# A change to a kernel

A Trainium2 kernel in raw Bass. Each change is traced through the code before it is run; then its result is given, and at the end why.

## The inputs

From the reference program:

~~~python
kernel_name = 'mk_seq_postln_d2_jaxref_r8_36e66a'
~~~

The reference program's inputs, by name, type and shape:

~~~text
L0_attn_x: float32 [4, 512, 512]
L0_attn_Wqkv: float32 [512, 384]
L0_attn_bqkv: float32 [384]
L0_attn_Wo: float32 [128, 512]
L0_attn_bo: float32 [512]
L0_ffn_gate_w: float32 [2048, 512]
L0_ffn_gate_scale: float32 [2048, 1]
L0_ffn_up_w: float32 [2048, 512]
L0_ffn_up_scale: float32 [2048, 1]
L0_ffn_down_w: float32 [512, 2048]
L0_ffn_down_scale: float32 [512, 1]
L1_attn_Wqkv: float32 [512, 384]
L1_attn_bqkv: float32 [384]
L1_attn_Wo: float32 [128, 512]
L1_attn_bo: float32 [512]
L1_ffn_w1: float32 [1376, 512]
L1_ffn_w2: float32 [1376, 512]
L1_ffn_w3: float32 [512, 1376]
~~~

## The kernel

This version passes the check below. Parts that the changes do not touch are left out, as marked.

~~~python
from contextlib import ExitStack
import numpy as np
import concourse.bass as bass
from concourse import mybir
F32 = mybir.dt.float32
F16 = mybir.dt.float16
BF16 = mybir.dt.bfloat16
F8 = mybir.dt.float8e4
I32 = mybir.dt.int32
ALU = mybir.AluOpType
ACT = mybir.ActivationFunctionType
AX = mybir.AxisListType
RMAX = bass.bass_isa.ReduceOp.max
P = 128
B, SEQ, H = 4, 512, 512
D = H // 4
KT = H // P
TT = SEQ // P
F0 = 2048
# ... lines 20 to 41 left out
BOUNDS = (NF4[:-1] + NF4[1:]) * np.float32(0.5)
STEPS = NF4[1:] - NF4[:-1]
NB = len(BOUNDS)
BIG = 2.0 ** 60
# ... lines 46 to 49 left out
def build(nc, io):
    ctx = ExitStack()
    with ctx:
        def sb(name, shape, dt=F32):
            return ctx.enter_context(nc.sbuf_tensor(name, shape, dt))
        def sem(name):
            return ctx.enter_context(nc.semaphore(name))
        def wait(eng, s, n):
            if not isinstance(n, int) or n > 0:
                eng.wait_ge(s, n)
        x_nat = sb("x_nat", [P, B * TT * H])
        xh = sb("xh", [P, KT, B * SEQ], F16)
        xl = sb("xl", [P, KT, B * SEQ], F16)
        reg_t = sb("reg_t", [P, 12288])
# ... lines 64 to 66 left out
        wqkv = sb("wqkv", [P, 1536])
# ... lines 68 to 81 left out
        asum = sb("asum", [P, 12])
        asum3 = sb("asum3", [P, 3])
        thr = sb("thr", [P, 3, 2])
        nmax = sb("nmax", [P, TT])
        rsum = sb("rsum", [P, TT])
        rinv = sb("rinv", [P, TT])
# ... lines 88 to 95 left out
        fac = sb("fac", [P, 12])
        def view(reg, lo, words, dt=F32):
            v = reg[:, lo:lo + words]
            return v if dt == F32 else v.bitcast(dt)
        tg = view(reg_t, 0, 4096, F16).rearrange("p (k f) -> p k f", k=KT)
# ... lines 101 to 107 stand in the diff
        hl1 = view(reg_t, 8448, 2816, F16).rearrange("p (k f) -> p k f", k=NT1)
        w12h = view(reg_a, 0, 5632, F16).rearrange("p (s f) -> p s f", f=P)
        w12l = view(reg_a, 5632, 5632, F16).rearrange("p (s f) -> p s f", f=P)
        xT = view(reg_a, 6144, 2048).rearrange("p (k f) -> p k f", k=KT)
        wraw1 = view(reg_a, 8192, 1536)
        raw2 = [view(reg_n, 2048 * i, 2048) for i in range(2)]
        nraw = view(reg_n, 0, STRIPE)
        nacc = view(reg_n, 1408, STRIPE)
        nrel = [view(reg_n, 2816 + 704 * i, 704, BF16) for i in range(2)]
        nhi = view(reg_n, 4224, 704, F16)
        nlo = view(reg_n, 4928, 704, F16)
        n3h = view(reg_n, 4224, NATW // 2, F16)
        n3l = view(reg_n, 4224 + NATW // 2, NATW // 2, F16)
        hring = view(reg_n, 5632, 1024, F16).rearrange("p (s f) -> p s f", s=4)
        lring = view(reg_n, 6656, 1024, F16).rearrange("p (s f) -> p s f", s=4)
        wq_h = view(wqkv, 0, 768, F16)
        wq_l = view(wqkv, 768, 768, F16)
# ... lines 125 to 136 left out
        bank = [ctx.enter_context(nc.psum_tensor(f"bank{i}", [P, 512], F32)) for i in range(8)]
        bank16 = [t[:, :].bitcast(F16) for t in bank]
        q_ps, k_ps, v_ps, o_ps = bank[0], bank[1], bank[2], bank[3]
        roll = bank[4:8]
        g_ps, u_ps = bank[0:2], bank[2:4]
        y_ps = bank[4:8]
        misc_ps = bank[3]
# ... lines 144 to 148 left out
        s_wraw1 = sem("s_wraw1")
        s_w1 = sem("s_w1")
        s_nraw = sem("s_nraw")
        s_out = sem("s_out")
# ... lines 153 to 158 stand in the diff
        v_rc = sem("v_rc")
        v_diag = sem("v_diag")
        v_sc1 = sem("v_sc1")
        v_init = sem("v_init")
        t_misc = sem("t_misc")
        v_misc = sem("v_misc")
        class AttnSems:
            def __init__(self, tag):
                self.q_mm = sem(tag + "_q_mm")
                self.k_mm = sem(tag + "_k_mm")
                self.v_mm = sem(tag + "_v_mm")
# ... lines 170 to 173 left out
                self.xt_mm = sem(tag + "_xt_mm")
                self.q_sb = sem(tag + "_q_sb")
                self.k_sb = sem(tag + "_k_sb")
                self.v_sb = sem(tag + "_v_sb")
                self.mx = sem(tag + "_mx")
                self.exp = sem(tag + "_exp")
# ... lines 180 to 184 left out
                self.ln = sem(tag + "_ln")
                self.xhi = sem(tag + "_xhi")
                self.xlo = sem(tag + "_xlo")
        class FfnSems:
            def __init__(self, tag):
# ... lines 190 to 192 left out
                self.xt_mm = sem(tag + "_xt_mm")
# ... lines 194 to 199 left out
                self.ln = sem(tag + "_ln")
                self.xb = sem(tag + "_xb")
                self.xcp = sem(tag + "_xcp")
                self.xhi = sem(tag + "_xhi")
                self.xlo = sem(tag + "_xlo")
# ... lines 205 to 212 left out
                self.tq_mm = sem(tag + "_tq_mm")
                self.tq_a = sem(tag + "_tq_a")
                self.tq_d = sem(tag + "_tq_d")
        at = [AttnSems(f"a{l}") for l in range(2)]
# ... lines 217 to 230 stand in the diff
                return io["w12n"][4 * m + c], STRIPE
            return io["tern"][m][c], 2048
        def tern_dst(m, c):
            return (tg, tu)[m][:, c, :] if m < 2 else td[:, 4 * c:4 * c + 4, :].rearrange("p k f -> p (k f)")
        def tern_mode(m):
            return {"saturate": False} if m == 2 else {}
        def chunk_wait(eng, n):
            eng.wait_ge(s_raw[n % 2], 16 * (n // 2 + 1))
        block = ctx.enter_context(nc.Block())
        @block.sync
        def _(sp):
            sp.dma_start(wqkv[:, :].rearrange("p (k f) -> p k f", k=KT), io["wqkv"][0]).then_inc(s_w0, 16)
            sp.dma_start(bcol[:, :, :], io["bcol"]).then_inc(s_const, 16)
            sp.dma_start(bv_bc[:, 0, :], io["bv"][0]).then_inc(s_const, 16)
            sp.dma_start(bv_bc[:, 1, :], io["bv"][1]).then_inc(s_const, 16)
            sp.dma_start(bo_bc[:, :], io["bo"][0]).then_inc(s_const, 16)
            sp.dma_start(wo[:, :], io["wo"][0]).then_inc(s_w0, 16)
# ... lines 248 to 268 stand in the diff
            sp.dma_start(bo_bc[:, :], io["bo"][1]).then_inc(s_w1, 16)
            def load_stripe(s):
                src = io["w12n"][s] if isinstance(s, int) else \
                    io["w12n"][bass.ds(s, 1), :, :].rearrange("a p f -> p (a f)")
                sp.dma_start(nraw, src).then_inc(s_nraw, 16)
            def copy_x(b):
                sp.wait_ge(ff[0].ln, b + 1)
                o = b * (TT * H)
                dst = x_nat[:, o:o + TT * H] if isinstance(b, int) else x_nat[:, bass.ds(o, TT * H)]
                sp.dma_start(dst, xs).then_inc(ff[0].xcp, 16)
            n_last = len(stream) - 1
            sp.wait_ge(v_raw, used_count(n_last))
            load_stripe(0)
            sp.wait_ge(nf.rel, NB)
            load_stripe(1)
            with sp.Fori(1, B) as b:
                sp.wait_ge(nf.rel, b * (2 * NB))
                load_stripe(b * 2)
                copy_x(b - 1)
                sp.wait_ge(nf.rel, b * (2 * NB) + NB)
                load_stripe(b * 2 + 1)
            def load_w3(c, dst, done):
                t, _, b0, nb = w3_part[c]
                sp.dma_start(dst[:, 0:nb * BLK], io["w3n"][t][:, b0 * BLK:(b0 + nb) * BLK]).then_inc(done, 16)
            sp.wait_ge(nf.rel, NSTR * NB)
            load_w3(2, am3[0], s_am3[0])
            sp.wait_ge(nf.dq, NSTR)
            load_w3(1, am3[1], s_am3[1])
            copy_x(B - 1)
            sp.wait_ge(v_am3, 2)
            load_w3(3, am3[1], s_am3[1])
            load_w3(0, am3[0], s_am3[0])
            for c in range(1, len(w3_part)):
                sp.wait_ge(n3.rel, c * NB)
                load_w3(c, nraw, s_nraw)
            with sp.Fori(0, B) as b:
                sp.wait_ge(ff[1].ln, b + 1)
                sp.dma_start(io["out"][bass.ds(b, 1), :, :, :].rearrange("a p t f -> p (a t) f"),
                             x_nat[:, bass.ds(b * (TT * H), TT * H)].rearrange("p (t f) -> p t f", t=TT)
                             ).then_inc(s_out, 16)
            sp.wait_ge(s_out, 16 * B)
        @block.gpsimd
        def _(pool):
            pool.memset(idf[:, :], 0.0).then_inc(p_init, 1)
            pool.memset(ones[:, :], 1.0).then_inc(p_init, 1)
            pool.wait_ge(p_init, 2)
            pool.affine_select(out=idf[:, :], in_=idf[:, :], compare_op=ALU.not_equal, fill=1.0, base=0,
                               pattern=[[-1, P]], channel_multiplier=1).then_inc(p_init, 1)
            pool.wait_ge(p_init, 3)
# ... lines 318 to 325 stand in the diff
                    v = x_nat[:, (b * TT + t) * H:(b * TT + t + 1) * H]
                    pool.tensor_tensor(v, v, bo_bc[:, :], ALU.add).then_inc(a.xb, 1)
            pool.wait_ge(s_const, 16 * 7)
# ... lines 329 to 334 stand in the diff
                pool.tensor_tensor(lring[:, j % 4, :], sring[:, j % 2, :], hring[:, j % 4, :],
                                   ALU.subtract).then_inc(f.lo, 1)
            def norm_stripe(s):
                pool.wait_ge(s_nraw, 16 * (s + 1))
                v = nraw.rearrange("p (b c) -> p b c", c=BLK)
                r = rc[:, bass.ds(s * SBLK, SBLK)].unsqueeze(2).to_broadcast([P, SBLK, BLK])
                pool.tensor_tensor(v, v, r, ALU.mult).then_inc(nf.xn, 1)
            def add_x(b):
                f = ff[0]
                pool.wait_ge(f.y_rd, 4 * b + 4)
                for t in range(TT):
                    off = (b * TT + t) * H
                    xn = x_nat[:, bass.ds(off, H)] if not isinstance(b, int) else x_nat[:, off:off + H]
# ... lines 348 to 357 left out
                        norm_stripe(2 * b + 1)
                    if j == 1 and not first:
                        add_x(b - 1)
            body(0, True)
# ... lines 362 to 368 stand in the diff
                if c == 0:
                    pool.wait_ge(v_rc, 2)
                else:
                    pool.wait_ge(s_nraw, 16 * (NSTR + c))
# ... lines 373 to 375 left out
                pool.tensor_tensor(v, v, r, ALU.mult).then_inc(n3.xn, 1)
            pool.wait_ge(s_w1, 32)
            pool.wait_ge(ff[0].xcp, 16 * B)
            for b in range(B):
                pool.wait_ge(ff[0].xlo, 4 * (b + 1))
# ... lines 381 to 383 left out
            def body1(b, first):
# ... lines 385 to 387 left out
                for j in range(NT1):
                    n = b * NT1 + j
                    pool.wait_ge(f.hi, n + 1)
                    pool.tensor_tensor(hl1[:, j, :], sring[:, j % 2, :],
                                       hh1[:, j, :], ALU.subtract).then_inc(f.lo, 1)
# ... lines 393 to 401 left out
        def _(act):
            def load_xT(b):
                act.dma_start(xT, io["xT"][b]).then_inc(s_xT, 16)
            load_xT(0)
            act.wait_ge(v_init, 2)
            def sum_abs(m):
                for c in range(4):
                    n = stream.index(("sum", m, c))
# ... lines 410 to 415 stand in the diff
                sc = SCALE if l == 0 else fac[:, 7:8]
                act.activation(u["qT"], q_ps[:, :], ACT.Identity, bias=bqs[:, l:l + 1], scale=sc).then_inc(a.q_sb, 1)
            def x_hi(a, kt, src, b):
                act.activation(xh[:, kt, bass.ds(b * SEQ, SEQ)] if not isinstance(b, int) else
                               xh[:, kt, b * SEQ:(b + 1) * SEQ], src[:, :], ACT.Copy, scale=XSCALE).then_inc(a.xhi, 1)
            def attention(l):
                a, u = at[l], bufs[l]
                q_evac(l, 0)
# ... lines 424 to 429 stand in the diff
                        wait(act, a.t_mm, 4 * b)
                        act.activation(u["pr"][:, t, :], roll[t][:, :], ACT.Exp, bias=nmax[:, t:t + 1],
# ... lines 432 to 460 stand in the diff
            def relus_w3(c, k0, n):
                w = w3_part[c][3] * BLK
                for k in range(k0, k0 + n):
# ... lines 464 to 468 left out
                    act.activation(nrel[m % 2][:, 0:w], nraw[:, 0:w], ACT.Relu, scale=BIG,
                                   bias=-BIG * float(BOUNDS[k])).then_inc(n3.rel, 1)
            def relu_a(b, i):
                k0 = sum(sum(p) for p in SHARE_A[:b]) + sum(SHARE_A[b][:i])
                relus_w3(0, k0, SHARE_A[b][i])
            def w3_hi(c):
# ... lines 475 to 477 left out
                if half == 0:
                    wait(act, n3.tq_mm, 8 * t)
# ... lines 480 to 486 left out
            def ffn0():
# ... lines 488 to 495 left out
                def body(b, first):
                    for j in range(NT0):
# ... lines 498 to 501 left out
                        wait(act, f.lo, n - 1 if not first or j >= 2 else 0)
                        act.activation(sring[:, j % 2, :], g_ps[j % 2][:, :], ACT.Silu,
                                       scale=g_sc[:, j:j + 1]).then_inc(f.silu, 1)
                        k0 = sum(SHARE[half][:j])
                        for k in range(k0, k0 + SHARE[half][j]):
# ... lines 507 to 511 left out
                            act.activation(nrel[(k + half) % 2], nraw, ACT.Relu, scale=BIG,
                                           bias=-BIG * float(BOUNDS[k])).then_inc(nf.rel, 1)
                        act.wait_ge(f.h, n + 1)
                        wait(act, f.d_mm, n - 3 if not first or j >= 4 else 0)
                        act.activation(hring[:, j % 4, :], sring[:, j % 2, :], ACT.Copy).then_inc(f.hi, 1)
                        if j == SPLIT or (j == 0 and not first):
                            sd = s - 1
                            act.wait_ge(nf.dq, sd + 1)
                            wait(act, f.tq_mm, 4 * sd if not (first and j == SPLIT) else 0)
# ... lines 521 to 525 left out
                        if j == 6 and not first:
                            for kt, pb in enumerate((g_ps[1], u_ps[1], g_ps[0], u_ps[0])):
                                act.wait_ge(f.xt_mm, 4 * (b - 1) + kt + 1)
# ... lines 529 to 536 left out
                for kt in range(KT):
                    act.wait_ge(f.xt_mm, 4 * (B - 1) + kt + 1)
                    x_hi(f, kt, y_ps[kt], B - 1)
            def ffn1():
                f = ff[1]
                def body(b, first):
                    for j in range(NT1):
# ... lines 544 to 547 left out
                        act.activation(sring[:, j % 2, :], g_ps[j % 2][:, :], ACT.Silu,
                                       scale=g1_sc[:, j:j + 1]).then_inc(f.silu, 1)
# ... lines 550 to 561 left out
                    if first:
                        relus_w3(2, sum(SHARE_F[1]), NB - sum(SHARE_F[1]))
# ... lines 564 to 571 left out
            attention(0)
            ffn0()
            attention(1)
# ... lines 575 to 592 stand in the diff
                    i = 0
                    for kt in range(KT):
                        for w, x, c0 in passes:
                            m = pe.matmul(ps[:, :], w[:, kt, part * D:(part + 1) * D], x[:, kt, c0:c0 + SEQ],
# ... lines 597 to 602 stand in the diff
                    for kt in range(KT):
                        for w, x, c0 in passes:
                            m = pe.matmul(v_ps[:, t * D:(t + 1) * D], x[:, kt, c0 + t * P:c0 + (t + 1) * P],
                                          w[:, kt, 2 * D:3 * D], start=(i == 0), stop=(i == np_ - 1))
                            i += 1
                m.then_inc(a.v_mm, 1)
            def transpose_x(src, done, banks, kts):
                for kt in kts:
                    for t in range(TT):
                        m = pe.transpose(banks[kt][:, t * P:(t + 1) * P], src[:, t * H + kt * P:t * H + (kt + 1) * P],
                                         idf[:, :])
# ... lines 614 to 620 stand in the diff
                    if l == 1 and b == 0:
                        pe.wait_ge(ff[0].xlo, 4 * B)
                    for t in range(TT):
                        wait(pe, a.y_rd, 4 * (b - 1) + t + 1)
# ... lines 625 to 633 stand in the diff
                        pe.wait_ge(v_diag, 1)
                        pe.wait_ge(a.o_sb, b)
                        for t in range(2):
# ... lines 637 to 658 stand in the diff
                        pe.wait_ge((a.pt_a, a.pt_d)[kt % 2], 2 * b + kt // 2 + 1)
# ... lines 660 to 667 stand in the diff
                for kt in range(KT):
                    transpose_x(x_nat[:, (B - 1) * TT * H:B * TT * H], a.xt_mm, roll, [kt])
            def ffn0():
                f = ff[0]
# ... lines 672 to 678 stand in the diff
                                          start=(j == 0 and part == 0), stop=(j == NT0 - 1 and part == 1))
                    m.then_inc(f.d_mm, 1)
                def tq(s, j, n, full):
                    e = (j + 1) % 2
                    pe.wait_ge(nf.lo, s + 1)
                    for i, (pb, src, s0, ns, used, d) in enumerate(
# ... lines 685 to 687 left out
                        for k in range(ns):
                            m = pe.transpose(pb[:, :].bitcast(F16)[:, k * P:(k + 1) * P],
                                             src[:, (s0 + k) * P:(s0 + k + 1) * P], idh[:, :])
                        m.then_inc(f.tq_mm, 1)
                def body(b, first):
                    c0 = b * SEQ
                    for j in range(NT0):
# ... lines 695 to 701 stand in the diff
                                pe.wait_ge(used, n - 1)
                            if j in (SPLIT + 3, SPLIT + 4):
                                pe.wait_ge(tqs, 2 * (2 * b) + j - SPLIT - 2)
                            if j in (3, 4) and not first:
                                pe.wait_ge(tqs, 2 * (2 * b - 1) + j - 2)
                            if j in (7, 8) and not first:
                                pe.wait_ge(f.xlo, 4 * (b - 1) + 2 * (j - 7) + k + 1)
                            i = 0
                            for kt in range(KT):
                                for x in (xh, xl):
                                    xv = x[:, kt, bass.ds(c0, SEQ)] if not first else x[:, kt, 0:SEQ]
# ... lines 713 to 716 left out
                        if j >= 2 or not first:
                            if j == 2:
                                if first:
                                    pe.wait_ge(at[0].xlo, 4 * B)
# ... lines 721 to 727 left out
                        if j == 6 and not first:
                            pe.wait_ge(f.ln, b)
# ... lines 730 to 739 left out
                pe.wait_ge(f.ln, B)
                transpose_x(xs, f.xt_mm, y_ps, range(KT))
            def ffn1():
                f = ff[1]
                def body(b, first):
                    c0 = b * SEQ
                    for j in range(NT1):
                        n = b * NT1 + j
                        if j == 0:
                            pe.wait_ge(at[1].xlo, 4 * (b + 1))
# ... lines 750 to 761 left out
                        if first and j == 7:
                            pe.wait_ge(at[1].xlo, 4 * B)
# ... lines 764 to 789 left out
                def transpose_w3(groups):
                    for i in groups:
# ... lines 792 to 794 left out
                        for part, (src, used) in enumerate(((n3h, n3.tq_a), (n3l, n3.tq_d))):
                            wait(pe, used, i - 1)
# ... lines 797 to 814 left out
        def _(dve):
            TS, TTo, STT = dve.tensor_scalar, dve.tensor_tensor, dve.scalar_tensor_tensor
            def pow2_of(out, src):
                TS(out, src, TINY, None, ALU.max)
                dve.drain()
                o = out.bitcast(I32)
                TS(o, o, 0x7F800000, None, ALU.bitwise_and)
                dve.drain()
            def inverse_pow2(out, p2, bits):
                m = TS(out.bitcast(I32), p2.bitcast(I32), -1.0, float((254 + bits) << 23), ALU.mult, ALU.add)
                dve.drain()
                return m
# ... lines 827 to 855 stand in the diff
                    dve.bn_stats(stats[:, t, :], src(t))
                dve.drain()
                for t in range(TT):
                    dve.bn_aggr(mv[:, t, :], stats[:, t, :])
                dve.drain()
            def ln_rsqrt():
                var, y, z = nv[:, 0, :], nv[:, 1, :], nv[:, 2, :]
                TS(var, mv[:, :, 1], EPS, None, ALU.add)
                dve.drain()
                TS(y.bitcast(I32), var.bitcast(I32), 1, None, ALU.logical_shift_right)
                dve.drain()
                TS(y.bitcast(I32), y.bitcast(I32), -1.0, float(0x5F3759DF), ALU.mult, ALU.add)
                dve.drain()
                for _ in range(3):
                    STT(out=z, in0=y, scalar=-0.5, in1=y, op0=ALU.mult, op1=ALU.mult)
                    dve.drain()
                    TTo(z, z, var, ALU.mult)
                    dve.drain()
                    STT(out=y, in0=z, scalar=1.5, in1=y, op0=ALU.add, op1=ALU.mult)
                    dve.drain()
            def ln_apply(src, dst, done):
                for t in range(TT):
                    m = TS(dst(t), src(t), mv[:, t, 0:1], nv[:, 1, t:t + 1], ALU.subtract, ALU.mult)
                m.then_inc(done, 1)
            def layernorm(src, dst, done):
                ln_stats(src)
                ln_rsqrt()
                ln_apply(src, dst, done)
            def x_lo(a, kt, src, b):
                c = slice(b * SEQ, (b + 1) * SEQ) if isinstance(b, int) else bass.ds(b * SEQ, SEQ)
                STT(out=xl[:, kt, c], in0=src[:, :], scalar=XSCALE, in1=xh[:, kt, c], op0=ALU.mult,
                    op1=ALU.subtract).then_inc(a.xlo, 1)
            def attention(l):
                a, u = at[l], bufs[l]
                def k_evac(b):
                    dve.wait_ge(a.k_mm, b + 1)
                    if l == 0:
                        TS(u["kT"], k_ps[:, :], bcol[:, 0, 1:2], None, ALU.add).then_inc(a.k_sb, 1)
                    else:
                        TS(u["kT"], k_ps[:, :], fac[:, 6:7], bcol[:, 1, 1:2], ALU.mult, ALU.add).then_inc(a.k_sb, 1)
                def v_evac(b):
                    dve.wait_ge(a.v_mm, b + 1)
                    wait(dve, a.o_mm, b)
                    out = u["v"].rearrange("p (t f) -> p t f", t=TT)
                    src = v_ps[:, :].rearrange("p (t f) -> p t f", t=TT)
                    bias = bv_bc[:, l, :].unsqueeze(1).to_broadcast([P, TT, D])
                    if l == 0:
                        TTo(out, src, bias, ALU.add).then_inc(a.v_sb, 1)
# ... lines 904 to 960 stand in the diff
            def stt(ph, k, w, slot, m):
                dve.wait_ge(ph.rel, m + 1)
                if k == 0:
                    TS(nacc[:, 0:w], nrel[slot][:, 0:w], float(STEPS[0]), float(NF4[0]), ALU.min,
                       ALU.add).then_inc(ph.stt, 1)
                else:
                    STT(out=nacc[:, 0:w], in0=nrel[slot][:, 0:w], scalar=float(STEPS[k]), in1=nacc[:, 0:w],
                        op0=ALU.min, op1=ALU.add).then_inc(ph.stt, 1)
                dve.drain()
            def dequant(ph, scales, nb):
                v = nacc[:, 0:nb * BLK].rearrange("p (b c) -> p b c", c=BLK)
                TTo(v, v, scales.unsqueeze(2).to_broadcast([P, nb, BLK]), ALU.mult).then_inc(ph.dq, 1)
            def ffn0():
                f = ff[0]
                def nf_lo(s):
                    dve.wait_ge(nf.hi, s + 1)
                    TTo(nlo, nacc, nhi, ALU.subtract).then_inc(nf.lo, 1)
                    dve.drain()
# ... lines 979 to 987 left out
                def scale_y(b):
                    dve.wait_ge(f.d_mm, NT0 * (b + 1))
                    for t in range(TT):
                        TTo(tile_of(t), y_ps[t][:, :], sc_bc[:, :], ALU.mult).then_inc(f.y_rd, 1)
                def body(b, first):
                    for j in range(NT0):
# ... lines 994 to 998 left out
                        STT(out=sring[:, j % 2, :], in0=u_ps[j % 2][:, :], scalar=u_sc[:, j:j + 1],
                            in1=sring[:, j % 2, :], op0=ALU.mult, op1=ALU.mult).then_inc(f.h, 1)
# ... lines 1001 to 1017 left out
                        if j == 9 and not first:
                            dve.wait_ge(f.xcp, b * 16)
                            dve.wait_ge(f.xt_mm, 4 * b)
# ... lines 1021 to 1027 left out
                        if j == 6 and not first:
                            for kt, pb in enumerate((g_ps[1], u_ps[1], g_ps[0], u_ps[0])):
                                dve.wait_ge(f.xhi, 4 * (b - 1) + kt + 1)
# ... lines 1031 to 1039 left out
                for kt in range(KT):
                    dve.wait_ge(f.xhi, 4 * (B - 1) + kt + 1)
# ... lines 1042 to 1053 left out
            def w3_lo(c):
# ... lines 1055 to 1057 left out
                TTo(n3l[:, cs:cs + w], nacc[:, 0:w], n3h[:, cs:cs + w], ALU.subtract).then_inc(n3.lo, 1)
                dve.drain()
# ... lines 1060 to 1065 left out
            def ffn1():
# ... lines 1067 to 1069 left out
                def residual(b):
# ... lines 1071 to 1075 left out
                    for t in range(TT):
                        tmp = ytmp[:, t * H:(t + 1) * H]
                        TTo(tmp, y_ps[t][:, :], sc_bc[:, :], ALU.mult).then_inc(f.y_rd, 1)
                    dve.drain()
# ... lines 1080 to 1082 left out
                    dve.drain()
                    layernorm(xv, xv, f.ln)
                    dve.drain()
                def body(b, first):
                    for j in range(NT1):
# ... lines 1088 to 1090 left out
                        STT(out=sring[:, j % 2, :], in0=u_ps[j % 2][:, :], scalar=u1_sc[:, j:j + 1],
                            in1=sring[:, j % 2, :], op0=ALU.mult, op1=ALU.mult).then_inc(f.h, 1)
# ... lines 1093 to 1119 left out
            def split_wqkv1():
                dve.wait_ge(p_red, 2)
                pow2_of(fac[:, 6:7], fac[:, 5:6])
                inverse_pow2(fac[:, 7:8], fac[:, 6:7], WBITS)
                dve.wait_ge(at[0].v_mm, B)
                TS(wraw1, wraw1, fac[:, 7:8], None, ALU.mult)
                dve.drain()
                dve.tensor_copy(wq_h, wraw1)
                dve.drain()
                TTo(wq_l, wraw1, wq_h, ALU.subtract)
                TS(fac[:, 6:7], fac[:, 6:7], 2.0 ** -(WBITS + XS_BITS), None, ALU.mult)
                dve.drain()
                TS(fac[:, 7:8], fac[:, 6:7], SCALE, None, ALU.mult)
            def block_scales(c0, nr, nb, r0):
# ... lines 1134 to 1137 left out
                dve.drain()
# ... lines 1139 to 1141 left out
                TTo(v, v, rinvp2[:, r0:r0 + nr].unsqueeze(2).to_broadcast([P, nr, nb]), ALU.mult).then_inc(v_rc, 1)
                dve.drain()
            def w3_scales():
                for slot, c in ((1, 1), (0, 2), (1, 3), (0, 0)):
# ... lines 1146 to 1148 left out
                    dve.tensor_reduce(am[:, k0:k0 + nb], am3[slot][:, 0:nb * BLK].rearrange("p (b c) -> p b c", c=BLK),
                                      AX.X, ALU.max, apply_absolute_value=True).then_inc(v_am3, 1)
                dve.drain()
                block_scales(8 * SBLK, 2, PBLK, 2 * NT1)
                dve.wait_ge(p_red, 3)
                TS(fac[:, 10:11], fac[:, 9:10], TINY, None, ALU.max)
                dve.drain()
                inverse_pow2(fac[:, 11:12], fac[:, 10:11], -5)
                TS(g1_sc[:, :], rp2[:, 0:NT1], 2.0 ** -(WBITS + XS_BITS), None, ALU.mult)
                TS(u1_sc[:, :], rp2[:, NT1:2 * NT1], 2.0 ** -(WBITS + XS_BITS), fac[:, 11:12], ALU.mult, ALU.mult)
                TS(rp2[:, 22:24], rp2[:, 22:24], fac[:, 10:11], 2.0 ** (5 - WBITS), ALU.mult, ALU.mult)
                dve.drain()
            def w3_diag():
                for t in range(2):
# ... lines 1163 to 1169 stand in the diff
                    m = dve.tensor_copy(dst[:, :, r, :], src)
                m.then_inc(v_sc1, 1)
            dve.memset(asum3[:, :], 0.0)
            dve.wait_ge(s_const, 16 * 7)
            TTo(tmp16[:, 0:NT0], g_sc[:, :], u_sc[:, :], ALU.mult)
            dve.drain()
# ... lines 1176 to 1183 stand in the diff
            TS(g_sc[:, :], g_sc[:, :], 1.0 / XSCALE, None, ALU.mult)
            TS(u_sc[:, :], u_sc[:, :], 1.0 / XSCALE, fac[:, 3:4], ALU.mult, ALU.mult)
# ... lines 1186 to 1194 stand in the diff
            dve.drain()
            dve.tensor_reduce(fac[:, 8:9], tmp16[:, 0:NT1], AX.X, ALU.max).then_inc(v_init, 1)
            ffn0()
            dve.memset(n3h[:, PAIR:NATW], 0.0)
            dve.memset(n3l[:, PAIR:NATW], 0.0)
            dve.drain()
# ... lines 1201 to 1204 left out
def kernel(**inputs):
# ... lines 1206 to 1240 left out
    io = {
# ... lines 1242 to 1254 left out
~~~

## The check

Each version is built for the chip and then run in the instruction-level simulator with its race detector on. The run must end, and the outputs must be finite and agree with the reference within bounds. A version can fail by a data race, a semaphore race, a deadlock, NaN or inf, wrong values, a read of memory that it has not written, or a refusal by the build. The simulator fills memory that was never written with NaN and refuses most reads of bytes that still belong to an earlier tile.

## Change 1, to the kernel above

~~~diff
--- before.py
+++ after.py
@@ -101,7 +101,7 @@
         tu = view(reg_t, 4096, 4096, F16).rearrange("p (k f) -> p k f", k=KT)
         td = view(reg_t, 8192, 2048, F8).rearrange("p (k f) -> p k f", k=NT0)
         xs = view(reg_t, 10240, 2048)
-        tneg = view(reg_t, 10240, 1024, F16)
+        below = [view(reg_t, 10240 + 1024 * i, 1024, BF16) for i in range(2)]
         w3h = view(reg_t, 0, 2816, F16).rearrange("p (k f) -> p k f", k=NT1)
         w3l = view(reg_t, 2816, 2816, F16).rearrange("p (k f) -> p k f", k=NT1)
         hh1 = view(reg_t, 5632, 2816, F16).rearrange("p (k f) -> p k f", k=NT1)
@@ -153,6 +153,9 @@
         p_init = sem("p_init")
         p_red = sem("p_red")
         a_sum = sem("a_sum")
+        a_neg = sem("a_neg")
+        v_tern = sem("v_tern")
+        v_wmax = sem("v_wmax")
         v_raw = sem("v_raw")
         s_am3 = [sem("s_am30"), sem("s_am31")]
         v_am3 = sem("v_am3")
@@ -217,14 +220,13 @@
         ff = [FfnSems(f"f{l}") for l in range(2)]
         nf = QuantSems("nf")
         n3 = QuantSems("n3")
-        stream = ([("sum", m, c) for m in (0, 1) for c in range(4)]
-                  + [("tern", 0, c) for c in range(4)] + [("sum", 2, c) for c in range(4)]
-                  + [("tern", 1, c) for c in range(4)] + [("tern", 2, c) for c in range(4)]
+        stream = ([("sum", m, c) for m in range(3) for c in range(4)]
+                  + [("tern", m, c) for m in range(3) for c in range(4)]
                   + [("amax", m, c) for m in range(2) for c in range(4)])
         def chunk_user(n):
-            return "act" if stream[n][0] == "sum" else "dve"
+            return {"sum": a_sum, "tern": v_tern, "amax": v_raw}[stream[n][0]]
         def used_count(n):
-            return sum(chunk_user(i) == chunk_user(n) for i in range(n + 1))
+            return sum(stream[i][0] == stream[n][0] for i in range(n + 1))
         w3_part = [(t, half, half * SBLK, SBLK if half == 0 else PBLK - SBLK) for t in range(2) for half in range(2)]
         def chunk_src(kind, m, c):
             if kind == "amax":
@@ -248,21 +250,22 @@
             sp.dma_start(g_sc[:, :], io["gsc"]).then_inc(s_const, 16)
             sp.dma_start(u_sc[:, :], io["usc"]).then_inc(s_const, 16)
             sp.dma_start(sc_bc[:, :], io["dsc"]).then_inc(s_const, 16)
-            sp.dma_start(wraw1, io["wqkv1"]).then_inc(s_wraw1, 16)
             def load_x(b):
                 sp.dma_start(x_nat[:, b * TT * H:(b + 1) * TT * H].rearrange("p (t f) -> p t f", t=TT),
                              io["xn"][b]).then_inc(s_xn[b], 16)
             load_x(0)
             for n, (kind, m, c) in enumerate(stream):
                 if n >= 2:
-                    sp.wait_ge({"act": a_sum, "dve": v_raw}[chunk_user(n - 2)], used_count(n - 2))
+                    sp.wait_ge(chunk_user(n - 2), used_count(n - 2))
                 src, w = chunk_src(kind, m, c)
                 dst = raw2[n % 2][:, 0:w]
                 if len(src.shape) == 3:
                     dst = dst.rearrange("p (k f) -> p k f", k=src.shape[1])
                 sp.dma_start(dst, src).then_inc(s_raw[n % 2], 16)
-                if n in (3, 7, 11):
-                    load_x(n // 4 + 1)
+                if n in (8, 12, 16):
+                    load_x(n // 4 - 1)
+                if n == 10:
+                    sp.dma_start(wraw1, io["wqkv1"]).then_inc(s_wraw1, 16)
             sp.wait_ge(at[0].y_mm, B * TT)
             sp.dma_start(wo[:, :], io["wo"][1]).then_inc(s_w1, 16)
             sp.wait_ge(at[0].xb, B * TT)
@@ -318,8 +321,6 @@
             pool.tensor_copy(idh[:, :], idf[:, :]).then_inc(p_init, 1)
             pool.wait_ge(v_init, 1)
             pool.partition_all_reduce(fac[:, 1:2], fac[:, 0:1], P, RMAX).then_inc(p_red, 1)
-            pool.wait_ge(v_init, 3)
-            pool.partition_all_reduce(fac[:, 5:6], fac[:, 4:5], P, RMAX).then_inc(p_red, 1)
             def add_bo(l, b):
                 a = at[l]
                 for t in range(TT):
@@ -329,6 +330,8 @@
             for b in range(B):
                 pool.wait_ge(s_xn[b], 16)
                 add_bo(0, b)
+            pool.wait_ge(v_wmax, 1)
+            pool.partition_all_reduce(fac[:, 5:6], fac[:, 4:5], P, RMAX).then_inc(p_red, 1)
             def lo0(n, j):
                 f = ff[0]
                 pool.wait_ge(f.hi, n + 1)
@@ -362,7 +365,7 @@
             with pool.Fori(1, B) as b:
                 body(b, False)
             add_x(B - 1)
-            pool.wait_ge(v_init, 5)
+            pool.wait_ge(v_init, 4)
             pool.partition_all_reduce(fac[:, 9:10], fac[:, 8:9], P, RMAX).then_inc(p_red, 1)
             def norm_w3(c):
                 t, half, b0, nb = w3_part[c]
@@ -410,6 +413,15 @@
                     chunk_wait(act, n)
                     act.activation(raw2[n % 2], raw2[n % 2], ACT.Abs,
                                    accum_out=asum[:, 4 * m + c:4 * m + c + 1]).then_inc(a_sum, 1)
+            def compare(m, c):
+                n = stream.index(("tern", m, c))
+                chunk_wait(act, n)
+                act.wait_ge(v_misc, 2)
+                i = 4 * m + c
+                wait(act, v_tern, i - 1)
+                act.activation(below[i % 2], raw2[n % 2], ACT.Relu, scale=BIG, bias=thr[:, m, 1:2])
+                act.drain()
+                act.activation(below[i % 2], below[i % 2], ACT.Exp, scale=-BIG).then_inc(a_neg, 1)
             def q_evac(l, b):
                 a, u = at[l], bufs[l]
                 act.wait_ge(a.q_mm, b + 1)
@@ -424,6 +436,7 @@
                 if l == 0:
                     act.wait_ge(a.v_mm, 1)
                     load_xT(1)
+                    sum_abs(0)
                 for b in range(B):
                     for t in range(TT):
                         act.wait_ge(a.mx, 4 * b + t + 1)
@@ -432,29 +445,33 @@
                                        accum_out=rsum[:, t:t + 1]).then_inc(a.exp, 1)
                     if b + 1 < B:
                         q_evac(l, b + 1)
-                        if l == 0 and b + 2 < B:
-                            act.wait_ge(a.v_mm, b + 2)
-                            load_xT(b + 2)
+                    if l == 0 and b == 0:
+                        sum_abs(1)
+                    if l == 0 and b >= 1:
+                        compare(b - 1, 0)
                     if l == 1:
                         relu_a(b, 0)
-                    if b >= 1:
-                        for kt in range(KT):
-                            act.wait_ge(a.xt_mm, 4 * (b - 1) + kt + 1)
-                            x_hi(a, kt, roll[kt], b - 1)
                     if l == 1 and b == 0:
                         act.wait_ge(ff[0].xcp, 16 * B)
                     for kt in (0, 2):
                         act.wait_ge(a.t_mm, 4 * b + kt + 1)
                         act.activation(u["pT"][:, kt, :], roll[kt][:, :], ACT.Copy).then_inc(a.pt_a, 1)
+                    if l == 0 and b + 2 < B:
+                        act.wait_ge(a.v_mm, b + 2)
+                        load_xT(b + 2)
                     act.wait_ge(a.o_mm, b + 1)
                     act.activation(u["oT"], o_ps[:, :], ACT.Copy).then_inc(a.o_sb, 1)
+                    if b >= 1:
+                        for kt in range(KT):
+                            act.wait_ge(a.xt_mm, 4 * (b - 1) + kt + 1)
+                            x_hi(a, kt, roll[kt], b - 1)
+                    if l == 0 and b == 0:
+                        sum_abs(2)
+                    if l == 0 and b >= 1:
+                        for c in range(1, 4):
+                            compare(b - 1, c)
                     if l == 1:
                         relu_a(b, 1)
-                    if l == 0 and b == 0:
-                        sum_abs(0)
-                        sum_abs(1)
-                    if l == 0 and b == 1:
-                        sum_abs(2)
                 for kt in range(KT):
                     act.wait_ge(a.xt_mm, 4 * (B - 1) + kt + 1)
                     x_hi(a, kt, roll[kt], B - 1)
@@ -575,18 +592,19 @@
             ffn1()
         @block.tensor
         def _(pe):
-            def project(l, b):
+            def operands(l, b):
+                if l == 0:
+                    return [(wqkv[:, :].rearrange("p (k f) -> p k f", k=KT), xT, 0)]
+                wh = wq_h.rearrange("p (k f) -> p k f", k=KT)
+                wl = wq_l.rearrange("p (k f) -> p k f", k=KT)
+                return [(wh, xh, b * SEQ), (wh, xl, b * SEQ), (wl, xh, b * SEQ)]
+            def project_qk(l, b):
                 a = at[l]
                 if l == 0:
                     pe.wait_ge(s_xT, 16 * (b + 1))
-                    w = wqkv[:, :].rearrange("p (k f) -> p k f", k=KT)
-                    passes = [(w, xT, 0)]
                 else:
-                    wh = wq_h.rearrange("p (k f) -> p k f", k=KT)
-                    wl = wq_l.rearrange("p (k f) -> p k f", k=KT)
-                    c0 = b * SEQ
                     pe.wait_ge(ff[0].xlo, 4 * (b + 1))
-                    passes = [(wh, xh, c0), (wh, xl, c0), (wl, xh, c0)]
+                passes = operands(l, b)
                 np_ = KT * len(passes)
                 for part, (ps, mm, used) in enumerate(((q_ps, a.q_mm, a.q_sb), (k_ps, a.k_mm, a.k_sb))):
                     wait(pe, used, b)
@@ -597,6 +615,10 @@
                                           start=(i == 0), stop=(i == np_ - 1))
                             i += 1
                     m.then_inc(mm, 1)
+            def project_v(l, b):
+                a = at[l]
+                passes = operands(l, b)
+                np_ = KT * len(passes)
                 wait(pe, a.v_sb, b)
                 for t in range(TT):
                     i = 0
@@ -614,7 +636,8 @@
                     m.then_inc(done, 1)
             def attention(l):
                 a, u = at[l], bufs[l]
-                project(l, 0)
+                project_qk(l, 0)
+                project_v(l, 0)
                 for b in range(B):
                     pe.wait_ge(a.q_sb, b + 1)
                     pe.wait_ge(a.k_sb, b + 1)
@@ -625,9 +648,9 @@
                         pe.matmul(roll[t][:, :], u["qT"][:, t * P:(t + 1) * P], u["kT"], start=True,
                                   stop=True).then_inc(a.s_mm, 1)
                     if b + 1 < B:
-                        project(l, b + 1)
-                    if l == 0 and b in (1, 3):
-                        pe.wait_ge(v_misc, b)
+                        project_qk(l, b + 1)
+                    if l == 0 and b == 1:
+                        pe.wait_ge(v_misc, 1)
                         pe.wait_ge(a.o_sb, b)
                         pe.matmul(misc_ps[:, 0:3], ones[:, :], asum3[:, :], start=True, stop=True).then_inc(t_misc, 1)
                     if l == 1 and b == 1:
@@ -637,22 +660,17 @@
                             m = pe.matmul(misc_ps[:, t * P:(t + 1) * P], ones[:, :], diag3[:, t * P:(t + 1) * P],
                                           start=True, stop=True)
                         m.then_inc(t_misc, 1)
-                    if b >= 1:
-                        pe.wait_ge(a.ln, b)
-                        for kt in range(KT):
-                            pe.wait_ge(a.exp, 4 * b + kt + 1)
-                            transpose_x(x_nat[:, (b - 1) * TT * H:b * TT * H], a.xt_mm, roll, [kt])
                     pe.wait_ge(a.exp, 4 * b + 4)
                     for kt in range(KT):
-                        wait(pe, a.xlo, 4 * (b - 1) + kt + 1)
                         for t in range(TT):
                             m = pe.transpose(roll[kt][:, t * P:(t + 1) * P], u["pr"][:, t, kt * P:(kt + 1) * P],
                                              idf[:, :])
                         m.then_inc(a.t_mm, 1)
-                    pe.wait_ge(a.v_sb, b + 1)
+                    if b + 1 < B:
+                        project_v(l, b + 1)
                     wait(pe, a.o_sb, b)
-                    if l == 0 and b in (1, 3):
-                        pe.wait_ge(v_misc, b + 1)
+                    if l == 0 and b == 1:
+                        pe.wait_ge(v_misc, 2)
                     if l == 1 and b == 1:
                         pe.wait_ge(v_sc1, 1)
                     for kt in range(KT):
@@ -660,8 +678,12 @@
                         m = pe.matmul(o_ps[:, :], u["v"][:, kt * D:(kt + 1) * D], u["pT"][:, kt, :],
                                       start=(kt == 0), stop=(kt == KT - 1))
                     m.then_inc(a.o_mm, 1)
+                    if b >= 1:
+                        pe.wait_ge(a.ln, b)
+                        transpose_x(x_nat[:, (b - 1) * TT * H:b * TT * H], a.xt_mm, roll, range(KT))
                     pe.wait_ge(a.o_sb, b + 1)
                     for t in range(TT):
+                        wait(pe, a.xlo, 4 * (b - 1) + t + 1)
                         pe.matmul(roll[t][:, :], u["oT"][:, t * P:(t + 1) * P], wo[:, :], start=True,
                                   stop=True).then_inc(a.y_mm, 1)
                 pe.wait_ge(a.ln, B)
@@ -672,7 +694,7 @@
                 def down(n, j):
                     pe.wait_ge(f.lo, n + 1)
                     pe.ldweights(hring[:, j % 4, 0:P], tile_position=(0, 0))
-                    pe.wait_ge(v_raw, 12)
+                    pe.wait_ge(v_tern, 12)
                     for part, ring in enumerate((hring, lring)):
                         for t in range(TT):
                             m = pe.matmul(y_ps[t][:, :], ring[:, j % 4, t * P:(t + 1) * P], td[:, j, :],
@@ -695,7 +717,7 @@
                         n = b * NT0 + j
                         if j == 0:
                             pe.wait_ge(at[0].xlo, 4 * (b + 1))
-                            pe.wait_ge(v_raw, 8)
+                            pe.wait_ge(v_tern, 8)
                         for ps, w, mm, used, tqs, k in ((g_ps[j % 2], tg, f.g_mm, f.silu, nf.tq_a, 0),
                                                         (u_ps[j % 2], tu, f.u_mm, f.h, nf.tq_d, 1)):
                             if not first or j >= 2:
@@ -827,29 +849,25 @@
             def tern(m, c):
                 n = stream.index(("tern", m, c))
                 chunk_wait(dve, n)
-                raw = raw2[n % 2]
-                TS(tneg, raw, thr[:, m, 1:2], None, ALU.is_lt)
-                dve.drain()
-                STT(out=tern_dst(m, c), in0=raw, scalar=thr[:, m, 0:1], in1=tneg, op0=ALU.is_gt,
-                    op1=ALU.subtract, **tern_mode(m)).then_inc(v_raw, 1)
-                dve.drain()
+                i = 4 * m + c
+                dve.wait_ge(a_neg, i + 1)
+                STT(out=tern_dst(m, c), in0=raw2[n % 2], scalar=thr[:, m, 0:1], in1=below[i % 2], op0=ALU.is_ge,
+                    op1=ALU.subtract, **tern_mode(m)).then_inc(v_tern, 1)
             def absmax(m, c):
                 n = stream.index(("amax", m, c))
                 chunk_wait(dve, n)
                 k0 = (4 * m + c) * SBLK
                 dve.tensor_reduce(am[:, k0:k0 + SBLK], raw2[n % 2][:, 0:STRIPE].rearrange("p (b c) -> p b c", c=BLK),
                                   AX.X, ALU.max, apply_absolute_value=True).then_inc(v_raw, 1)
-            def thresholds(ms, count, done):
-                dve.wait_ge(a_sum, 4 * count)
-                dve.tensor_reduce(asum3[:, ms[0]:ms[-1] + 1], asum[:, 4 * ms[0]:4 * ms[-1] + 4].rearrange(
-                    "p (m c) -> p m c", c=4), AX.X, ALU.add).then_inc(v_misc, 1)
-                dve.wait_ge(t_misc, done)
-                for m in ms:
-                    TS(thr[:, m, 0:1], misc_ps[:, m:m + 1], 1.0 / (F0 * H), float(np.float32(0.7)), ALU.mult, ALU.mult)
-                dve.drain()
-                for m in ms:
-                    last = TS(thr[:, m, 1:2], thr[:, m, 0:1], -1.0, None, ALU.mult)
-                last.then_inc(v_misc, 1)
+            def sums():
+                dve.wait_ge(a_sum, 12)
+                dve.tensor_reduce(asum3[:, :], asum[:, :].rearrange("p (m c) -> p m c", c=4), AX.X,
+                                  ALU.add).then_inc(v_misc, 1)
+            def thresholds():
+                dve.wait_ge(t_misc, 1)
+                TS(thr[:, :, 0], misc_ps[:, 0:3], 1.0 / (F0 * H), -float(np.float32(0.7)), ALU.mult, ALU.mult)
+                dve.drain()
+                TS(thr[:, :, 1], thr[:, :, 0], BIG, None, ALU.mult).then_inc(v_misc, 1)
                 dve.drain()
             def ln_stats(src):
                 for t in range(TT):
@@ -904,57 +922,66 @@
                     else:
                         STT(out=out, in0=src, scalar=fac[:, 6:7], in1=bias, op0=ALU.mult,
                             op1=ALU.add).then_inc(a.v_sb, 1)
+                def tile(b):
+                    return lambda t: x_nat[:, (b * TT + t) * H:(b * TT + t + 1) * H]
                 k_evac(0)
                 v_evac(0)
                 for b in range(B):
                     for t in range(TT):
                         dve.wait_ge(a.s_mm, 4 * b + t + 1)
                         dve.tensor_reduce(nmax[:, t:t + 1], roll[t][:, :], AX.X, ALU.max, negate=True).then_inc(a.mx, 1)
+                    if l == 0 and b == 1:
+                        sums()
+                    if b >= 1:
+                        layernorm(tile(b - 1), tile(b - 1), a.ln)
                     if b + 1 < B:
                         k_evac(b + 1)
                     if l == 0 and b == 1:
-                        thresholds((0, 1), 2, 1)
-                    if l == 0 and b == 3:
-                        thresholds((2,), 3, 2)
+                        thresholds()
                     if l == 0 and b >= 1:
                         tern(b - 1, 0)
-                        tern(b - 1, 1)
                     if l == 1 and b == 0:
                         w3_scales()
                     if l == 1 and b == 1:
                         scales_to_rows()
                     if l == 1:
                         steps_a(b, 0)
-                    if b >= 1:
-                        for kt in range(KT):
-                            dve.wait_ge(a.xhi, 4 * (b - 1) + kt + 1)
-                            x_lo(a, kt, roll[kt], b - 1)
                     if l == 1 and b == 0:
                         dve.wait_ge(ff[0].xcp, 16 * B)
                         w3_diag()
                     for kt in (1, 3):
                         dve.wait_ge(a.t_mm, 4 * b + kt + 1)
                         dve.tensor_copy(u["pT"][:, kt, :], roll[kt][:, :]).then_inc(a.pt_d, 1)
+                    dve.wait_ge(a.exp, 4 * b + 4)
+                    dve.reciprocal(rinv[:, :], rsum[:, :])
                     if b + 1 < B:
                         v_evac(b + 1)
+                    if b >= 1:
+                        for kt in range(KT):
+                            dve.wait_ge(a.xhi, 4 * (b - 1) + kt + 1)
+                            x_lo(a, kt, roll[kt], b - 1)
                     if l == 0 and b >= 1:
-                        tern(b - 1, 2)
+                        tern(b - 1, 1)
+                    if l == 0 and b == 2:
+                        dve.wait_ge(s_wraw1, 16)
+                        dve.tensor_reduce(fac[:, 4:5], wraw1, AX.X, ALU.max,
+                                          apply_absolute_value=True).then_inc(v_wmax, 1)
                     if l == 1:
                         steps_a(b, 1)
-                    dve.wait_ge(a.exp, 4 * b + 4)
-                    dve.reciprocal(rinv[:, :], rsum[:, :])
                     dve.drain()
-                    def tile(t):
-                        return x_nat[:, (b * TT + t) * H:(b * TT + t + 1) * H]
                     for t in range(TT):
                         dve.wait_ge(a.y_mm, 4 * b + t + 1)
                         dve.wait_ge(a.xb, 4 * b + t + 1)
-                        STT(out=tile(t), in0=roll[t][:, :], scalar=rinv[:, t:t + 1], in1=tile(t), op0=ALU.mult,
+                        STT(out=tile(b)(t), in0=roll[t][:, :], scalar=rinv[:, t:t + 1], in1=tile(b)(t), op0=ALU.mult,
                             op1=ALU.add).then_inc(a.y_rd, 1)
+                    if l == 0 and b >= 1:
+                        tern(b - 1, 2)
+                        tern(b - 1, 3)
                     dve.drain()
-                    layernorm(tile, tile, a.ln)
-                    if l == 0 and b >= 1:
-                        tern(b - 1, 3)
+                layernorm(tile(B - 1), tile(B - 1), a.ln)
+                if l == 0:
+                    for c in range(4):
+                        absmax(0, c)
                 for kt in range(KT):
                     dve.wait_ge(a.xhi, 4 * (B - 1) + kt + 1)
                     x_lo(a, kt, roll[kt], B - 1)
@@ -1163,7 +1190,7 @@
                     m = TS(diag3[:, t * P:(t + 1) * P], idf[:, :], rp2[:, 22 + t:23 + t], None, ALU.mult)
                 m.then_inc(v_diag, 1)
             def scales_to_rows():
-                dve.wait_ge(t_misc, 3)
+                dve.wait_ge(t_misc, 2)
                 src = misc_ps[:, 0:2 * P].rearrange("p (t f) -> p t f", t=2)
                 dst = sc_bc[:, :].rearrange("p (t r f) -> p t r f", t=2, r=2)
                 for r in range(2):
@@ -1176,8 +1203,6 @@
             dve.tensor_reduce(fac[:, 0:1], tmp16[:, 0:NT0], AX.X, ALU.max, apply_absolute_value=True
                               ).then_inc(v_init, 1)
             TS(bqs[:, 0:2], bcol[:, :, 0], SCALE, None, ALU.mult).then_inc(v_init, 1)
-            dve.wait_ge(s_wraw1, 16)
-            dve.tensor_reduce(fac[:, 4:5], wraw1, AX.X, ALU.max, apply_absolute_value=True).then_inc(v_init, 1)
             dve.wait_ge(p_red, 1)
             pow2_of(fac[:, 2:3], fac[:, 1:2])
             inverse_pow2(fac[:, 3:4], fac[:, 2:3], -4)
@@ -1186,9 +1211,8 @@
             TS(sc_bc[:, :], sc_bc[:, :], fac[:, 2:3], 2.0 ** 4, ALU.mult, ALU.mult).then_inc(v_init, 1)
             dve.drain()
             attention(0)
-            for m in range(2):
-                for c in range(4):
-                    absmax(m, c)
+            for c in range(4):
+                absmax(1, c)
             dve.drain()
             block_scales(0, 2 * NT1, 8, 0)
             TTo(tmp16[:, 0:NT1], rp2[:, 0:NT1], rp2[:, NT1:2 * NT1], ALU.mult)
~~~

### Trace

1. Hunks in order.
   - `tneg` (reg_t 10240, 1024 words) becomes two BF16 `below` tiles at 10240 and 11264.
   - New semaphores `a_neg`, `v_tern`, `v_wmax`.
   - `stream` becomes 12 sums, 12 terns, 8 amax, with one counter per kind.
   - SP: the load of `wraw1` moves inside the stream, and the loads of `x` in it move to later chunks.
   - Pool: the second all-reduce moves after `add_bo` and waits `v_wmax`; a later wait on `v_init` goes from 5 to 4.
   - ACT: `compare` added; `sum_abs`, `load_xT` and `x_hi` move.
   - PE: `project` is split, `transpose_x` moves after the o matmul, one misc matmul remains, ffn0 waits `v_tern`.
   - DVE: `tern`, `sums`, `thresholds` rewritten; `layernorm`, `reciprocal`, `x_lo`, `absmax` move; `t_misc` 3 becomes 2.

2. Space and first writers. `below[1]` covers words 11264 to 12288, the end of `reg_t` and the second half of `xs`. `td` ends at 10240. The `bufs` lines are left out, so their placement is not shown. `below[i % 2]` is first written by ACT's Relu, rewritten by Exp after `act.drain()`, and read by DVE after `a_neg >= i + 1`. The printed uses of `xs` come in ffn0, after DVE has finished every tern.

3. Does the new arithmetic give the same ternary? `thr[..0]` is -T and `thr[..1]` is -T·2^60. Relu gives 2^60·max(raw-T, 0). `Exp` with scale -2^60 gives 1 where raw <= T and 0 above: the smallest nonzero gap, about 2^-30, is already a huge negative exponent. The STT is `(raw >= -T) - below`: raw > T gives 1-0, the middle gives 1-1, below -T gives 0-1. A magnitude of 5 reaches about 2^122, still finite. The values match the old ones, and -1, 0, 1 are exact in F16 and F8.

4. Stream slots. Chunk n uses raw2[n%2]; SP refills after the user of n-2. n=2 waits `a_sum` 1, n=14 waits `v_tern` 1, n=24 waits `v_tern` 11, n=26 waits `v_raw` 1, and the last wait is `v_raw` 8. A tern chunk has two readers: ACT's Relu is drained before the Exp that raises `a_neg`, and DVE waits that before raising `v_tern`. Thus `v_tern` covers both. Reuse of `below`: compare i waits `v_tern >= i-1`, meaning tern i-2 is done. That closes both rings.

5. First trip, layer 0, b=0. ACT evacuates q, waits `v_mm` 1, loads xT(1), then runs `sum_abs(0)`; SP feeds chunks 0 to 3 on `a_sum`. Exps follow `mx`; `q_evac(1)` needs PE's `project_qk(1)`, which needs only `s_xT` 32 and evacuated banks. `sum_abs(1)` reaches 8. PE transposes after `exp` 4, then `project_v(1)` waits `v_sb` 1. ACT copies pT, waits `v_mm` 2 and reloads xT, whose readers have ended. After `o_sb` 1 it runs `sum_abs(2)` to 12. SP issues `load_x(1)` at n=8 and `wraw1` at n=10, both reachable.

6. Middle trip, b=1. DVE does `mx` 8, `sums` (`a_sum` 12 met), layernorm of tile 0, `k_evac(2)`, then `thresholds`. PE does `project_qk(2)`, `v_misc` 1, `o_sb` 1, the misc matmul in bank 3 and `t_misc` 1. DVE reads bank 3 and raises `v_misc` to 2, which PE waits before the o matmul in that bank. ACT's `compare(0,0)` waits `v_misc` 2; neither PE nor DVE needs ACT in between. DVE's `tern(0,0)` then takes `a_neg` 1. No cycle here.

7. Same trip, second half. PE takes `pt_a`/`pt_d`, runs o_mm 2, waits `ln` 1 and transposes x into roll. All four pT copies have been waited for, so the banks are free. ACT: `o_sb` 2, `x_hi`, then compares 1 to 3. DVE: `v_evac(2)` (`v_mm` 3, `o_mm` 2), `x_lo`, `tern(0,1)` on `a_neg` 2, then y. PE's y into roll[t] waits `xlo` t+1, which follows `xhi`. Compare 3 needs chunk 15, needing `v_tern` 2 from `tern(0,1)`; DVE is not blocked meanwhile, because `y_mm` comes from PE. Terns 2 and 3 follow, with `a_neg` 3 and 4.

8. The removed `pe.wait_ge(a.v_sb, b + 1)`. For b<3, `project_v(l, b + 1)` waits `v_sb >= b+1`. At b=3 no such call exists: is `u["v"]` read unordered? `v_evac(3)` runs on DVE in trip 2, ahead of that trip's `dve.drain()`. The `mx` reductions of trip 3 come later, exp follows them, and PE waits `a.exp` 16 before the transposes and the o matmul. The chain covers it. The removed per-kt `xlo` and `exp` waits protected an x transpose that now stands elsewhere.

9. Delayed reuse of statistics. `reciprocal` waits `exp` 4b+4 and is drained before y uses `rinv`. ACT's next write of `rsum` needs the next trip's `mx`, after that drain. Layernorm now starts after the drain that follows the y STTs; the last tile has its own call after the loop. PE waits `ln` b before transposing tile b-1.

10. Last trip and tail. `load_x(3)` is at n=16, needing `v_tern` 3, met at the end of b=1, so `xb` 16 is reachable. `v_wmax` comes in DVE trip 2 with `s_wraw1` already issued; Pool reaches it after four `add_bo` calls, giving `p_red` 2. Chunks 24 to 27 follow `v_tern` 11 and 12 and feed `absmax(0, c)`; chunks 28 to 31 need `v_raw` 3 to 6. Increments of `v_init` in the printed lines are fac0, bqs, sc_bc and fac8, so 4 is the total. `t_misc` is 1 from layer 0 plus 1 from layer 1, matching the new 2.

11. Layer 1. `project_qk` keeps the `ff[0].xlo` wait and `project_v` follows it on the queue. ACT runs `relu_a(b,1)` after `x_hi`, DVE `steps_a(b,1)` after `x_lo`, both before anything the other needs next; PE supplies `xt_mm` without the steps. `v_diag` is raised in trip 0 and PE waits for it in trip 1. Bodies of `steps_a` are left out.

12. Hardware rules. `act` reads and writes only SBUF in `compare`, and the STT has SBUF inputs at partition 0. The Trainium skill (PSUM page) makes two engines on one bank and quadrant an error; steps 6 to 8 found the roll and bank-3 reuses that they trace behind a wait.

13. Forecast: no fault was found, so a pass is expected. The riskiest new access is the last trip's read of `u["v"]`, closed by `pe.wait_ge(a.exp, 4 * b + 4)` through `mx` and the drain. The remaining doubt is the left-out placement of `bufs` and any left-out wait on a renamed counter.

Verdict before the run: it passes the check (chance of passing: 83 in 100).

### Result

The version passed the check.

## Why change 1 passed

A near version deadlocked:

~~~text
DeadlockException: Deadlock detected!
simulate(): machine quiescent with 28 timeline(s) still parked — deadlock:
  core 0 I-1337: parked on SemWait { wait: SyncWait { sync_type: semaphore, id: 155, ant_name: Some("a1_o_mm"), wait_mode: sem_ge_imm, wait_value: Some(2), wait_reg: None }, receive_overhead_ns: 8 }
  core 0 I-183: parked on SemWait { wait: SyncWait { sync_type: semaphore, id: 211, ant_name: Some("n3_rel"), wait_mode: sem_ge_imm, wait_value: Some(15), wait_reg: None }, receive_overhead_ns: 0 }
[cut]
~~~

From that version to this one:

~~~diff
--- before.py
+++ after.py
@@ -1191,5 +1191,5 @@
                 m.then_inc(v_diag, 1)
             def scales_to_rows():
-                dve.wait_ge(t_misc, 3)
+                dve.wait_ge(t_misc, 2)
                 src = misc_ps[:, 0:2 * P].rearrange("p (t f) -> p t f", t=2)
                 dst = sc_bc[:, :].rearrange("p (t r f) -> p t r f", t=2, r=2)
~~~

The count easiest to leave stale is `t_misc`. Layer 0 formerly raised it twice, under `if l == 0 and b in (1, 3):`. The change keeps one misc matmul, at `b == 1`; layer 1's diag matmul at `b == 1` gives the second and last increment. `dve.wait_ge(t_misc, 2)` in `scales_to_rows` matches that total.

The near version kept 3, which nothing can supply. DVE would stop there, before it raises `v_sc1`. PE waits for `v_sc1` 1 ahead of layer 1's second o matmul, so `a.o_mm` never reaches 2. That fits I-1337 parked on `a1_o_mm` at 2, likely ACT's `act.wait_ge(a.o_mm, b + 1)` at b=1. I-183, on `n3_rel` at 15, is likely SP's `sp.wait_ge(n3.rel, c * NB)` at c=1, starved because ACT's later Relus never run. DVE's own wait is not in the uncut part of the message.

The rule comes from the code: a wait may not exceed the increments its semaphore ever receives. The one differing line ties the message to this wait. The same hang on a chip is not run.

The trace in hindsight. The forecast was right. Step 10 decided the case: "1 from layer 0 plus 1 from layer 1, matching the new 2", which recounts correctly. The near run shows that this count was a real risk, although step 13 named the last trip's read of `u["v"]` as the riskiest access. Step 2 left the placement of `bufs` open, and step 11 left the bodies of `steps_a` open; the pass settles both for the simulator only.

To carry over. When a change removes a producer of a cumulative semaphore, recount all its increments and check every later wait on it, including waits in another layer's code such as `scales_to_rows`.
